# A change to a kernel

A Trainium2 kernel in Tile for eight cores. Each change is traced through the code before it is run; then its result is given, and at the end why.

## The inputs

From the reference program:

~~~python
kernel_name = 'mk_adaln_d1_jaxref_r4_a59ed6'
~~~

The reference program's inputs, by name, type and shape, before any split over the cores:

~~~text
L0_attn_x: bfloat16 [1, 2048, 1024]
L0_attn_A_log: bfloat16 [1024, 16]
L0_attn_D: bfloat16 [1024]
L0_attn_x_proj_w: bfloat16 [64, 1024]
L0_attn_dt_proj_w: bfloat16 [1024, 32]
L0_attn_dt_proj_b: bfloat16 [1024]
L0_ffn_gate_w: bfloat16 [2752, 1024]
L0_ffn_up_w: bfloat16 [2752, 1024]
L0_ffn_down_w: bfloat16 [1024, 2752]
L0_ffn_gate_a: bfloat16 [16, 1024]
L0_ffn_gate_b: bfloat16 [2752, 16]
L0_ffn_up_a: bfloat16 [16, 1024]
L0_ffn_up_b: bfloat16 [2752, 16]
L0_ffn_down_a: bfloat16 [16, 2752]
L0_ffn_down_b: bfloat16 [1024, 16]
L0_c: bfloat16 [1, 1024]
L0_wmod: bfloat16 [1024, 6144]
~~~

## The kernel

This version passes the check below.

~~~python
import concourse.bass as bass
import concourse.tile as tile
from concourse import mybir
from concourse.masks import make_identity
BF = mybir.dt.bfloat16
F32 = mybir.dt.float32
ALU = mybir.AluOpType
ACT = mybir.ActivationFunctionType
AX = mybir.AxisListType
GROUPS = [list(range(8))]
MESH = ("core_a", "core_b", "hbm")
D = 1024
NT = 2048
NS = 16
HO = 344
HS = [128, 128, 88]
EPS = 1e-5
CHUNKS = [512, 512, 512, 256, 256]
DVE_HC = (6, 7, 14, 15)
DVE_HC0 = (0, 1, 2, 3, 6, 7, 8, 9, 12, 13, 14, 15)
def input_shard_spec():
    return {
        "L0_attn_x": (None, MESH, None),
        "L0_attn_A_log": (MESH, None),
        "L0_attn_D": (MESH,),
        "L0_attn_dt_proj_w": (MESH, None),
        "L0_attn_dt_proj_b": (MESH,),
        "L0_ffn_gate_w": (MESH, None),
        "L0_ffn_up_w": (MESH, None),
        "L0_ffn_gate_b": (MESH, None),
        "L0_ffn_up_b": (MESH, None),
        "L0_ffn_down_w": (None, MESH),
        "L0_ffn_down_a": (None, MESH),
    }
def kernel(tc, ins, outs):
    nc = tc.nc
    pid = nc.partition_id()
    x = ins["L0_attn_x"]
    wmod = ins["L0_wmod"]
    out = outs[0]
    cst = tc.tile_pool(name="cst", bufs=1)
    scn = tc.tile_pool(name="scn", bufs=2)
    psp = tc.tile_pool(name="psp", bufs=1, space=bass.MemoryType.PSUM)
    with cst as cst, scn as scn, psp as psp:
        ident = cst.tile([128, 128], BF, name="ident")
        onec = cst.tile([128, 1], BF, name="onec")
        mhalf = cst.tile([128, 1], F32, name="mhalf")
        hn = cst.tile([128, NS, 512], BF, name="hn")
        hTo = cst.tile([128, NT], BF, name="hTo")
        xTo = cst.tile([128, 8, 256], BF, name="xTo")
        dt = cst.tile([128, NT], F32, name="dt")
        Aneg = cst.tile([128, NS], F32, name="Aneg")
        dtb = cst.tile([128, 1], F32, name="dtb")
        gao = cst.tile([128, 1], F32, name="gao")
        sbo = cst.tile([128, 1], F32, name="sbo")
        cbo = cst.tile([128, 1], F32, name="cbo")
        BT = cst.tile([128, 16, NS], BF, name="BT")
        dgD = cst.tile([128, 128], BF, name="dgD")
        gT = cst.tile([128, 8, HO], BF, name="gT")
        uT = cst.tile([128, 8, HO], BF, name="uT")
        dT = cst.tile([128, 3, D], BF, name="dT")
        bc_dram = nc.dram_tensor("bc_dram", [16, 8, 256], BF)
        pro_cm = tc.tile_pool(name="pro", bufs=1)
        pro = pro_cm.__enter__()
        ms_cm = tc.manual_schedule()
        ms_cm.__enter__()
        xn = pro.tile([128, 2, D], BF, name="xn")
        cT = pro.tile([128, 8], BF, name="cT")
        al = pro.tile([128, NS], BF, name="al")
        wm = pro.tile([128, 8, 256], BF, name="wm")
        wx = pro.tile([64, D], BF, name="wx")
        dd = pro.tile([128, 1], BF, name="dd")
        dw = pro.tile([128, 32], BF, name="dw")
        db_ = pro.tile([128, 1], BF, name="db_")
        nc.sync.dma_start(out=xn[:, 0, :], in_=x[0, 0:128, :])
        nc.scalar.dma_start(out=xn[:, 1, :], in_=x[0, 128:256, :])
        nc.sync.dma_start(out=cT[:], in_=ins["L0_c"][0, :].rearrange("(p k) -> p k", p=128))
        nc.scalar.dma_start(out=al[:], in_=ins["L0_attn_A_log"][:, :])
        nc.sync.dma_start(out=wx[:], in_=ins["L0_attn_x_proj_w"][:, :])
        nc.sync.dma_start(out=wm[:], in_=wmod[:, bass.ds(pid * 256, 256)].rearrange("(p k) c -> p k c", p=128))
        nc.sync.dma_start(out=dw[:], in_=ins["L0_attn_dt_proj_w"][:, :])
        nc.sync.dma_start(out=db_[:], in_=ins["L0_attn_dt_proj_b"][:].rearrange("(p o) -> p o", o=1))
        nc.sync.dma_start(out=dd[:], in_=ins["L0_attn_D"][:].rearrange("(p o) -> p o", o=1))
        p = {"raw": [], "la": []}
        p["gub"] = pro.tile([128, 2, 3, 112], BF, name="gub")
        nc.gpsimd.memset(p["gub"][:], 0.0)
        for nm in ("gate", "up"):
            t = pro.tile([128, 3, D], BF, name="raw_" + nm)
            nc.gpsimd.memset(t[64:128, 2, :], 0.0)
            p["raw"].append(t)
        def raw_load(j):
            nm = ("gate", "up")[j]
            t = p["raw"][j]
            src = ins[f"L0_ffn_{nm}_w"]
            if j == 1:
                nc.vector.memset(t[0:1, :, 0:1], 0.0)
            for h in range(3):
                if j == 0 and h == 1:
                    return
                nc.sync.dma_start(out=t[:HS[h], h], in_=src[128 * h:128 * h + HS[h], :])
        def raw_rest():
            t = p["raw"][0]
            src = ins["L0_ffn_gate_w"]
            nc.vector.memset(t[0:1, 1:3, 0:1], 0.0)
            for h in range(1, 3):
                nc.sync.dma_start(out=t[:HS[h], h], in_=src[128 * h:128 * h + HS[h], :])
        def lora_load(j):
            nm = ("gate", "up")[j]
            src = ins[f"L0_ffn_{nm}_b"]
            nc.sync.dma_start(out=p["gub"][:, j, 0:2, 96:112], in_=src[0:256, :].rearrange("(k p) r -> p k r", p=128))
            nc.sync.dma_start(out=p["gub"][0:88, j, 2, 96:112], in_=src[256:344, :])
            nc.sync.dma_start(out=p["raw"][j][96:112, 2, :], in_=ins[f"L0_ffn_{nm}_a"][:, :])
        lora_load(0)
        wg = pro.tile([128, 4, 8, 128], BF, name="wg")
        nc.sync.dma_start(out=wg[:, 0], in_=wmod[:, bass.ds(pid * 128 + 2048, 128)].rearrange("(p k) c -> p k c", p=128))
        raw_load(0)
        lora_load(1)
        make_identity(nc, ident[:])
        nc.vector.memset(onec[:], 1.0 / 1024)
        nc.vector.memset(mhalf[:], -0.5)
        warm = pro.tile([128, 512], BF, name="warm")
        nc.vector.memset(warm[:], 0.0)
        junk = psp.tile([128, 512], F32, name="junk", tag="z", bufs=1)
        def spin(n):
            for _ in range(n):
                nc.tensor.matmul(junk[:], warm[:, 0:128], warm[:], start=True, stop=True, skip_group_check=True)
        spin(10)
        def lora_t():
            for j in range(2):
                nc.gpsimd.tensor_copy(p["gub"][0:88, j, 2, 0:88], ident[0:88, 0:88])
            tail = p["tail"] = pro.tile([112, 2, HO], BF, name="tail")
            bp = psp.tile([112, 2, 3, 128], BF, name="bpp", tag="sm")
            for j in range(2):
                for k in range(3):
                    m = HS[k]
                    nc.tensor.transpose(bp[:, j, k, :m], p["gub"][:m, j, k, :], ident[:m, :m])
            for j in range(2):
                nc.scalar.copy(tail[:, j, :], bp[:, j].rearrange("p k t -> p (k t)")[:, :HO])
        def w_in(j, k):
            wp = psp.tile([128, 512], F32, name="wp", tag="gu", bufs=3)
            r = p["raw"][j]
            d = slice(128 * k, 128 * k + 128)
            nc.tensor.matmul(wp[:, :HO], r[0:112, 2, d], p["tail"][:, j, :], start=True, stop=False, skip_group_check=True)
            for h in range(2):
                nc.tensor.matmul(wp[:, 128 * h:128 * h + 128], r[:, h, d], ident[:], start=False, stop=(h == 1), skip_group_check=True)
            p["w", j, k] = wp
        def w_in2(j, k):
            nc.scalar.copy((gT, uT)[j][:, k, :], p["w", j, k][:, :HO])
        xh = pro.tile([128, 2, D], BF, name="xh")
        xhT = pro.tile([128, 8, 256], BF, name="xhT")
        th = pro.tile([128, 8], F32, name="th")
        sc = pro.tile([128, 8], BF, name="sc")
        epst = pro.tile([128, 1], F32, name="epst")
        sqd = pro.tile([128, 1], F32, name="sqd")
        nc.vector.memset(epst[:], EPS)
        nc.scalar.activation(sqd[:], epst[:], ACT.Tanh)
        nc.scalar.activation(th[:], cT[:], ACT.Tanh, scale=0.5)
        nc.scalar.activation(Aneg[:], al[:], ACT.Exp)
        nc.scalar.activation(sqd[:], epst[:], ACT.Sqrt)
        mv = pro.tile([128, 2, 2], F32, name="mv")
        rs = pro.tile([128, 2], F32, name="rs")
        for a in range(2):
            st = pro.tile([128, 2, 6], F32, name="st", tag="st", bufs=2)
            for q in range(2):
                nc.vector.bn_stats(st[:, q, :], xn[:, a, 512 * q:512 * q + 512])
            nc.vector.bn_aggr(mv[:, a], st[:])
            nc.scalar.activation(rs[:, a:a + 1], mv[:, a, 1:2], ACT.Sqrt, bias=epst[:])
        nc.vector.tensor_scalar(th[:], th[:], 0.5, 0.5, ALU.mult, ALU.add)
        nc.vector.tensor_tensor(sc[:], th[:], cT[:], ALU.mult)
        for a in range(2):
            nc.vector.reciprocal(rs[:, a:a + 1], rs[:, a:a + 1])
            nc.vector.tensor_scalar(xh[:, a, :], xn[:, a, :], mv[:, a, 0:1], rs[:, a:a + 1], ALU.subtract, ALU.mult)
        wxT = pro.tile([128, 8, 64], BF, name="wxT")
        wxp = psp.tile([128, 8, 64], BF, name="wxp", tag="gu", bufs=3)
        for k in range(8):
            nc.tensor.transpose(wxp[:, k, :], wx[:, 128 * k:128 * k + 128], ident[0:64, 0:64])
        nc.scalar.copy(wxT[:], wxp[:])
        hps = [psp.tile([128, 4, 2, 128], BF, name="hp", tag="gu", bufs=3) for _ in range(2)]
        mp = psp.tile([128, 2], F32, name="mp", tag="sm")
        for a in range(2):
            for k in range(8):
                nc.tensor.transpose(hps[k // 4][:, k % 4, a, :], xh[:, a, 128 * k:128 * k + 128], ident[:])
            if a == 0:
                for j in range(2):
                    for k in range(8):
                        nc.tensor.matmul(mp[:, j:j + 1], wm[:, k, 128 * j:128 * j + 128], sc[:, k:k + 1], start=(k == 0), stop=(k == 7))
        ms = pro.tile([128, 2], F32, name="ms")
        nc.vector.tensor_copy(ms[:], mp[:])
        raw_rest()
        mg = pro.tile([128, 8, 2], F32, name="mg")
        with tc.collective(replica_groups=GROUPS, shared_outs=[mg[:]], sems=1) as cc:
            inc = cc.remote_dma_broadcast_einops(mg[:], ms[:], remote_sem=cc.sems[0], repeat="R p f -> S p R f")
            cc.wait_inc(cc.sems[0], inc, acquire=[mg[:]])
        for k2 in range(4):
            dst = xhT[:, 2 * k2:2 * k2 + 2, :]
            src = hps[k2 // 2][:, 2 * (k2 % 2):2 * (k2 % 2) + 2].rearrange("p k a t -> p k (a t)")
            if k2 % 2 == 0:
                nc.vector.tensor_copy(dst, src)
            else:
                nc.scalar.copy(dst, src)
        dwp = psp.tile([32, 128], BF, name="dwp", tag="gu", bufs=3)
        nc.tensor.transpose(dwp[:], dw[:], ident[:])
        dwT = pro.tile([32, 128], BF, name="dwT")
        nc.scalar.copy(dwT[:], dwp[:])
        spin(11)
        mall = mg[:].rearrange("p r j -> p (r j)")
        ca1 = pro.tile([128, 8], F32, name="ca1")
        sab = pro.tile([128, 8], BF, name="sab")
        nc.vector.tensor_copy(sab[:], mall[:, 0:8])
        nc.vector.tensor_scalar(ca1[:], mall[:, 8:16], 1.0, None, ALU.add)
        wxs = pro.tile([128, 8, 64], BF, name="wxs")
        for q in range(2):
            k = slice(4 * q, 4 * q + 4)
            nc.vector.tensor_tensor(wxs[:, k], wxT[:, k], ca1[:, k].rearrange("p k -> p k ()").to_broadcast([128, 4, 64]), ALU.mult)
        xb = psp.tile([64, 1], F32, name="xb", tag="sm")
        for k in range(8):
            nc.tensor.matmul(xb[:], wxT[:, k, :], sab[:, k:k + 1], start=(k == 0), stop=(k == 7))
        xpp = psp.tile([64, 256], F32, name="xpp", tag="gu", bufs=3)
        for k in range(8):
            nc.tensor.matmul(xpp[:], wxs[:, k, :], xhT[:, k, :], start=(k == 0), stop=(k == 7))
        xbs = pro.tile([64, 1], F32, name="xbs")
        nc.vector.tensor_copy(xbs[:], xb[:])
        xps = pro.tile([64, 256], BF, name="xps")
        nc.vector.tensor_scalar(xps[:], xpp[:], xbs[:], None, ALU.add)
        raw_load(1)
        spw = pro.tile([128, 1], F32, name="spw")
        nc.scalar.activation(spw[0:64, :], xbs[:], ACT.Softplus)
        xhTo = pro.tile([128, 8, 256], BF, name="xhTo")
        xpd = pro.tile([48, 8, 256], BF, name="xpd")
        with tc.collective(replica_groups=GROUPS, shared_outs=[xhTo[:], xpd[:], bc_dram[:]], sems=3, stream="a") as cc:
            inc0 = cc.remote_dma_broadcast_einops(xhTo[:], xhT[:], remote_sem=cc.sems[2], rearrange="R p S f -> S p R f")
            inc = cc.remote_dma_broadcast_einops(xpd[:], xps[0:48, :], remote_sem=cc.sems[0], repeat="R p f -> S p R f")
            inc2 = cc.remote_dma_broadcast_einops(bc_dram[:], xps[48:64, :], remote_sem=cc.sems[1], repeat="R p f -> S p R f")
            cc.wait_inc(cc.sems[2], inc0, acquire=[xhTo[:]])
            cc.wait_inc(cc.sems[0], inc, acquire=[xpd[:]])
            cc.wait_inc(cc.sems[1], inc2, acquire=[bc_dram[:]])
        nc.gpsimd.tensor_scalar(Aneg[:], Aneg[:], -1.0, None, ALU.mult)
        nc.gpsimd.tensor_copy(dtb[:], db_[:])
        gp_ = psp.tile([128, 1], F32, name="gap", tag="sm")
        for k in range(8):
            nc.tensor.matmul(gp_[:], wg[:, 0, k, :], sc[:, k:k + 1], start=(k == 0), stop=(k == 7))
        lora_t()
        for k in range(0, 2):
            w_in(0, k)
            w_in2(0, k)
        def clamp(dst, src, n, half):
            sg = pro.tile([128, 8], F32, name="sg", tag="sg", bufs=2)
            nc.vector.tensor_scalar(sg[:, :n], src, 0.0, None, ALU.is_ge)
            nc.vector.tensor_scalar(sg[:, :n], sg[:, :n], 2.0 * half, -1.0 * half, ALU.mult, ALU.add)
            ng = pro.tile([128, 8], F32, name="ng", tag="ng", bufs=2)
            nc.vector.tensor_scalar(ng[:, :n], src, -1.0, 0.25, ALU.mult, ALU.max)
            nc.vector.tensor_tensor(dst, src, ng[:, :n], ALU.max)
            nc.vector.tensor_tensor(dst, dst, sg[:, :n], ALU.mult)
        T0 = [sum(CHUNKS[:c]) for c in range(len(CHUNKS))]
        us, uts = {}, {}
        def make_u(c):
            t0, T = T0[c], CHUNKS[c]
            u = scn.tile([128, 512], BF, name="u", tag="u")
            nc.vector.scalar_tensor_tensor(u[:, :T], dt[:, t0:t0 + T], gao[:], hTo[:, t0:t0 + T], ALU.mult, ALU.mult)
            us[c] = u
        def make_ut(c):
            nb = CHUNKS[c] // 128
            utp = psp.tile([128, 4, 128], BF, name="utp", tag="sm")
            for b in range(nb):
                nc.tensor.transpose(utp[:, b, :], us[c][:, 128 * b:128 * b + 128], ident[:])
            ut = scn.tile([128, 4, 128], BF, name="ut", tag="ut")
            (nc.scalar.copy if c else nc.vector.tensor_copy)(ut[:, :nb], utp[:, :nb])
            uts[c] = ut
        gas = pro.tile([128, 1], F32, name="gas")
        nc.vector.tensor_copy(gas[:], gp_[:])
        clamp(gao[:], gas[:], 1, 1.0)
        gaD = pro.tile([128, 1], F32, name="gaD")
        nc.vector.tensor_tensor(gaD[:], gao[:], dd[:], ALU.mult)
        nc.vector.tensor_scalar(dgD[:], ident[:], gaD[:], None, ALU.mult)
        sao = pro.tile([128, 2], F32, name="sao")
        nc.vector.tensor_copy(sao[:, 0:1], mall[:, bass.ds(pid, 1)])
        nc.vector.tensor_scalar(sao[:, 1:2], mall[:, bass.ds(pid + 8, 1)], 1.0, None, ALU.add)
        xf = xhTo[:].rearrange("p r t -> p (r t)")
        def modulate(q):
            nc.vector.tensor_scalar(hTo[:, 512 * q:512 * q + 512], xf[:, 512 * q:512 * q + 512], sao[:, 1:2], sao[:, 0:1], ALU.mult, ALU.add)
        modulate(0)
        xd = xpd[:].rearrange("p r t -> p (r t)")
        dps = [psp.tile([128, 512], F32, name="dp", tag=t_, bufs=3) for t_ in ("b", "b", "b", "gu")]
        for q in range(4):
            nc.tensor.matmul(dps[q][:], dwT[:], xd[0:32, 512 * q:512 * q + 512], start=True, stop=True)
            nc.scalar.activation(dt[:, 512 * q:512 * q + 512], dps[q][:], ACT.Softplus, bias=dtb[:])
        btps = []
        for q in range(2):
            btp = psp.tile([128, 8, NS], BF, name="btp", tag="gu", bufs=3)
            for b in range(8):
                t_ = (8 * q + b) * 128
                nc.tensor.transpose(btp[:, b, :], xd[32:48, t_:t_ + 128], ident[32:48, 32:48])
            btps.append(btp)
        nc.vector.tensor_copy(BT[:, 0:8, :], btps[0][:])
        make_u(0)
        make_ut(0)
        nc.vector.tensor_copy(BT[:, 8:16, :], btps[1][:])
        for q in range(1, 4):
            modulate(q)
        xTp = pro.tile([128, 8, 256], BF, name="xTp")
        xps_ = {}
        def x_tr(k2):
            hp = psp.tile([128, 2, 2, 128], BF, name="hp2", tag="gu", bufs=3)
            for k in range(2):
                for a in range(2):
                    nc.tensor.transpose(hp[:, k, a, :], xn[:, a, 256 * k2 + 128 * k:256 * k2 + 128 * k + 128], ident[:])
            xps_[k2] = hp
        def x_ev(k2):
            nc.scalar.copy(xTp[:, 2 * k2:2 * k2 + 2, :], xps_[k2][:].rearrange("p k a t -> p k (a t)"))
        def x_exchange():
            with tc.collective(replica_groups=GROUPS, shared_outs=[xTo[:]], sems=1, stream="a") as cc:
                inc = cc.remote_dma_broadcast_einops(xTo[:], xTp[:], remote_sem=cc.sems[0], rearrange="R p S f -> S p R f")
                cc.wait_inc(cc.sems[0], inc, acquire=[xTo[:]])
        bcv = bc_dram[:].rearrange("k r t -> k (r t)")
        NCH = len(CHUNKS)
        T0 = [sum(CHUNKS[:c]) for c in range(NCH)]
        events = []
        state = {"ffn": None}
        def at(t, fn):
            events.append((t, len(events), fn))
        def run_until(t):
            while events:
                events.sort(key=lambda e: (e[0], e[1]))
                if events[0][0] > t:
                    return
                events.pop(0)[2]()
        dgs, cts, ans, hcs, zs = {}, {}, {}, {}, {}
        def load_c(c, q):
            t0, T = T0[c], CHUNKS[c]
            ct = scn.tile([128, 4, 512], BF, name="Ct", tag="Ct", bufs=4)
            nc.sync.dma_start(out=ct[:, :, :T], in_=bcv[4 * q:4 * q + 4, t0:t0 + T].rearrange("n t -> () n t").to_broadcast([128, 4, T]))
            cts[c, q] = ct
        def make_dg0(q):
            for b in range(CHUNKS[0] // 128):
                if q == 0:
                    dgs[0, b] = scn.tile([128, NS, 128], BF, name="db", tag="db", bufs=8)
                nc.gpsimd.affine_select(out=dgs[0, b][:, 4 * q:4 * q + 4, :], in_=BT[:, b, 4 * q:4 * q + 4].rearrange("p n -> p n ()").to_broadcast([128, 4, 128]), pattern=[[0, 4], [-1, 128]], base=0, channel_multiplier=1, compare_op=ALU.is_equal, fill=0.0)
        def make_dg(c, b):
            db = scn.tile([128, NS, 128], BF, name="db", tag="db", bufs=8)
            nc.gpsimd.affine_select(out=db[:], in_=BT[:, T0[c] // 128 + b, :].rearrange("p n -> p n ()").to_broadcast([128, NS, 128]), pattern=[[0, NS], [-1, 128]], base=0, channel_multiplier=1, compare_op=ALU.is_equal, fill=0.0)
            dgs[c, b] = db
        def exp_(c, n):
            t0, T = T0[c], CHUNKS[c]
            an = scn.tile([128, 512], F32, name="an", tag="an", bufs=7)
            nc.scalar.activation(an[:, :T], dt[:, t0:t0 + T], ACT.Exp, scale=Aneg[:, n:n + 1])
            ans[c, n] = an
        bps = {}
        def mul_b(c, n):
            nb = CHUNKS[c] // 128
            bp = psp.tile([128, 512], F32, name="bp", tag="b", bufs=3)
            for b in range(nb):
                nc.tensor.matmul(bp[:, 128 * b:128 * b + 128], uts[c][:, b, :], dgs[c, b][:, n, :], start=True, stop=True, skip_group_check=True)
            bps[c, n] = bp
        def scan_(c, n):
            T = CHUNKS[c]
            init = hn[:, n, CHUNKS[c - 1] - 1:CHUNKS[c - 1]] if c else 0.0
            nc.vector.tensor_tensor_scan(hn[:, n, :T], ans[c, n][:, :T], bps[c, n][:, :T], init, ALU.mult, ALU.add)
        def mul_c(c, n):
            T = CHUNKS[c]
            ct = cts[c, n // 4]
            if n in (DVE_HC if c else DVE_HC0):
                if n % 2:
                    hc = scn.tile([128, 2, 512], BF, name="hcv", tag="hcv", bufs=2)
                    nc.vector.tensor_tensor(hc[:, :, :T], hn[:, n - 1:n + 1, :T], ct[:, n % 4 - 1:n % 4 + 1, :T], ALU.mult)
                    hcs[c, n - 1], hcs[c, n] = hc[:, 0, :T], hc[:, 1, :T]
            else:
                hc = scn.tile([128, 512], BF, name="hc", tag="hc", bufs=6)
                nc.gpsimd.tensor_tensor(hc[:, :T], hn[:, n, :T], ct[:, n % 4, :T], ALU.mult)
                hcs[c, n] = hc[:, :T]
        def sum_z(c, n):
            t0, T = T0[c], CHUNKS[c]
            nb = T // 128
            if n == 0:
                zs[c] = psp.tile([128, 512], F32, name="z", tag="z", bufs=1)
            z = zs[c]
            nc.tensor.matmul(z[:, :T], ident[:], hcs[c, n], start=(n == 0), stop=False, skip_group_check=True)
            if n == NS - 1:
                nc.tensor.matmul(z[:, :T], dgD[:], hTo[:, t0:t0 + T], start=False, stop=False, skip_group_check=True)
                nc.tensor.matmul(z[:, :T], ident[:], xTo[:].rearrange("p r t -> p (r t)")[:, t0:t0 + T], start=False, stop=True, skip_group_check=True)
        def plan_ffn(c, now):
            ffn = state["ffn"]
            T = CHUNKS[c]
            t0 = T0[c]
            nb = T // 128
            f = T / 512
            z = zs[c]
            v = {}
            def stats():
                x1 = ffn.tile([128, 512], BF, name="x1", tag="x1", bufs=3)
                sq = ffn.tile([128, 512], BF, name="sq", tag="sq", bufs=1)
                nc.scalar.copy(x1[:, :T], z[:, :T])
                nc.scalar.activation(sq[:, :T], z[:, :T], ACT.Square)
                sp = psp.tile([128, 4, 2], F32, name="sp", tag="sm")
                for b in range(nb):
                    nc.tensor.matmul(sp[:, b, 0:1], x1[:, 128 * b:128 * b + 128], onec[:], start=True, stop=True, skip_group_check=True)
                    nc.tensor.matmul(sp[:, b, 1:2], sq[:, 128 * b:128 * b + 128], onec[:], start=True, stop=True, skip_group_check=True)
                v["x1"], v["sp"] = x1, sp
            def stats2():
                ss = ffn.tile([128, 4, 2], F32, name="ss", tag="ss", bufs=2)
                nc.vector.tensor_copy(ss[:, :nb], v["sp"][:, :nb])
                sg = ffn.tile([128, 64], F32, name="sg", tag="sg", bufs=2)
                sg = sg[:, :16 * nb].rearrange("p (r b f) -> p r b f", r=8, b=nb)
                with tc.collective(replica_groups=GROUPS, shared_outs=[sg], sems=1, stream="s") as cc:
                    inc = cc.remote_dma_broadcast_einops(sg, ss[:, :nb], remote_sem=cc.sems[0], repeat="R p b f -> S p R b f")
                    cc.wait_inc(cc.sems[0], inc, acquire=[sg])
                v["sg"] = sg
            def norm1():
                sr = ffn.tile([128, 4, 2], F32, name="sr", tag="sr", bufs=1)
                nc.vector.tensor_reduce(sr[:, :nb], v["sg"].rearrange("p r b f -> p b f r"), AX.X, ALU.add)
                m2 = ffn.tile([128, 4], F32, name="m2", tag="m2", bufs=1)
                nc.vector.tensor_tensor(m2[:, :nb], sr[:, :nb, 0], sr[:, :nb, 0], ALU.mult)
                rn = ffn.tile([128, 4], F32, name="rn", tag="rn", bufs=1)
                nc.vector.scalar_tensor_tensor(m2[:, :nb], sr[:, :nb, 1], EPS, m2[:, :nb], ALU.add, ALU.subtract)
                nc.gpsimd.tensor_tensor(rn[:, :nb], m2[:, :nb], mhalf[:].to_broadcast([128, nb]), ALU.pow)
                v["sr"], v["rn"] = sr, rn
            def norm2():
                sr, rn = v["sr"], v["rn"]
                rnb = ffn.tile([128, 2, 4], BF, name="rnb", tag="rnb", bufs=1)
                nc.vector.tensor_copy(rnb[:, 0, :nb], rn[:, :nb])
                nc.vector.scalar_tensor_tensor(rnb[:, 1, :nb], sr[:, :nb, 0], -1.0, rn[:, :nb], ALU.mult, ALU.mult)
                rb = psp.tile([128, 512], F32, name="rb", tag="gu", bufs=3)
                nb_ = psp.tile([128, 512], F32, name="nb", tag="gu", bufs=3)
                for j, ps in enumerate((rb, nb_)):
                    for b in range(nb):
                        nc.tensor.matmul(ps[:, 128 * b:128 * b + 128], rnb[:, j, b:b + 1].to_broadcast([128, 128]), ident[:], start=True, stop=True, skip_group_check=True)
                v["rb"], v["nb"] = rb, nb_
            def norm3():
                h2 = ffn.tile([128, 512], BF, name="h2", tag="h2", bufs=2)
                t1 = ffn.tile([128, 512], F32, name="t1", tag="t1", bufs=1)
                nc.vector.tensor_tensor(t1[:, :T], v["x1"][:, :T], v["rb"][:, :T], ALU.mult)
                nc.vector.tensor_tensor(t1[:, :T], t1[:, :T], v["nb"][:, :T], ALU.add)
                nc.scalar.activation(h2[:, :T], t1[:, :T], ACT.Identity, bias=sbo[:], scale=cbo[:])
                v["h2"] = h2
            def gather():
                ha = ffn.tile([128, 8 * 512], BF, name="ha", tag="ha", bufs=2)
                ha = ha[:, :8 * T].rearrange("p (r t) -> p r t", r=8)
                with tc.collective(replica_groups=GROUPS, shared_outs=[ha], sems=1, stream="h") as cc:
                    inc = cc.remote_dma_broadcast_einops(ha, v["h2"][:, :T], remote_sem=cc.sems[0], repeat="R p f -> S p R f")
                    cc.wait_inc(cc.sems[0], inc, acquire=[ha])
                v["ha"] = ha
                v["hid"] = ffn.tile([128, 3, 512], BF, name="hid", tag="hid", bufs=2)
            def mm(k3, W, key):
                m, c0 = HS[k3], 128 * k3
                ps = psp.tile([128, 512], F32, name="g" + key, tag="gu", bufs=3)
                for k in range(8):
                    nc.tensor.matmul(ps[:m, :T], W[:, k, c0:c0 + m], v["ha"][:, k, :], start=(k == 0), stop=(k == 7))
                v[key, k3] = ps
            def act_g(k3):
                m = HS[k3]
                tn = ffn.tile([128, 512], BF, name="tn", tag="tn", bufs=2)
                nc.scalar.activation(tn[:m, :T], v["g", k3][:m, :T], ACT.Tanh, scale=0.5)
                nc.vector.scalar_tensor_tensor(tn[:m, :T], tn[:m, :T], 1.0, v["g", k3][:m, :T], ALU.add, ALU.mult)
                v["t", k3] = tn
            def act_u(k3):
                m = HS[k3]
                uu = ffn.tile([128, 512], BF, name="uu", tag="uu", bufs=2)
                nc.scalar.copy(uu[:m, :T], v["u", k3][:m, :T])
                nc.vector.tensor_tensor(v["hid"][:m, k3, :T], v["t", k3][:m, :T], uu[:m, :T], ALU.mult)
            def down(b, hh):
                if b == 0 and hh == 0:
                    v["pt"] = ffn.tile([128, 4, D], BF, name="pt", tag="pt", bufs=2)
                dp = psp.tile([128, 512], F32, name="dpp", tag="gu", bufs=3)
                for k3 in range(3):
                    m = HS[k3]
                    nc.tensor.matmul(dp[:], v["hid"][:m, k3, 128 * b:128 * b + 128], dT[:m, k3, 512 * hh:512 * hh + 512], start=(k3 == 0), stop=(k3 == 2))
                v["d", b, hh] = dp
            def evac(b, hh):
                nc.scalar.copy(v["pt"][:, b, 512 * hh:512 * hh + 512], v["d", b, hh][:])
            def resid():
                xp_ = psp.tile([128, 4, 128], BF, name="xr", tag="gu", bufs=3)
                for b in range(nb):
                    nc.tensor.transpose(xp_[:, b, :], v["x1"][:, 128 * b:128 * b + 128], ident[:])
                own = v["pt"][:, :nb, bass.ds(pid * 128, 128)]
                nc.vector.tensor_tensor(own, own, xp_[:, :nb], ALU.add)
            def scatter():
                pt = v["pt"][:, :nb]
                ro = ffn.tile([16, 4, D], BF, name="ro", tag="ro", bufs=1)
                ro = ro[:, :nb]
                with tc.collective(replica_groups=GROUPS, shared_outs=[ro], shared_ins=[pt], sems=1, stream="r") as cc:
                    inc = cc.remote_dma_broadcast_einops(ro, pt, remote_sem=cc.sems[0], reduce="R (S i) b f -> S i b f", op=ALU.add)
                    cc.wait_inc(cc.sems[0], inc, acquire=[ro], acquire_for_writing=[pt])
                v["ro"] = ro
            def spread():
                og = ffn.tile([128, 4, D], BF, name="og", tag="og", bufs=1)
                og = og[:, :nb]
                with tc.collective(replica_groups=GROUPS, shared_outs=[og], sems=1, stream="o") as cc:
                    inc = cc.remote_dma_broadcast_einops(og, v["ro"], remote_sem=cc.sems[0], repeat="R i b f -> S (R i) b f")
                    cc.wait_inc(cc.sems[0], inc, acquire=[og])
                v["og"] = og
            def store():
                nc.sync.dma_start(out=out[0, t0:t0 + T, :].rearrange("(b p) d -> p b d", p=128), in_=v["og"])
            stats()
            at(now + 3.3, stats2)
            at(now + 6.8, norm1)
            at(now + 8.5, norm2)
            at(now + 9.8, norm3)
            at(now + 12.0, gather)
            t = max(now + 14.5 + 2.9 * f, state.get("pe", 0.0))
            q = 2.9 * f
            for k3 in range(3):
                at(t, lambda k3=k3: mm(k3, gT, "g"))
                at(t + q, lambda k3=k3: act_g(k3))
                at(t + q, lambda k3=k3: mm(k3, uT, "u"))
                at(t + 2 * q, lambda k3=k3: act_u(k3))
                t += 2 * q
            t += 1.2
            for b in range(nb):
                for hh in range(2):
                    at(t, lambda b=b, hh=hh: down(b, hh))
                    at(t + 1.2, lambda b=b, hh=hh: evac(b, hh))
                    t += 1.1
            state["pe"] = t
            at(t + 0.5, resid)
            t = max(t + 2.0, state.get("ro", 0.0))
            at(t, scatter)
            t += 2.5 + 5.8 * f
            t = max(t, state.get("og", 0.0))
            at(t, spread)
            state["ro"] = t + 0.1
            t += 2.0 + 2.9 * f
            at(t, store)
            state["og"] = t + 0.1
        def late_loads():
            for j in range(1, 4):
                nc.sync.dma_start(out=wg[:, j], in_=wmod[:, bass.ds(pid * 128 + 2048 + 1024 * j, 128)].rearrange("(p k) c -> p k c", p=128))
            rawd = p["rawd"] = pro.tile([128, 8, HO], BF, name="rawd")
            nc.sync.dma_start(out=rawd[:], in_=ins["L0_ffn_down_w"][:, :].rearrange("(k p) h -> p k h", p=128))
            lda = p["lda"] = pro.tile([16, HO], BF, name="lda")
            nc.sync.dma_start(out=lda[:], in_=ins["L0_ffn_down_a"][:, :])
            ldb = p["ldb"] = pro.tile([128, 8, 16], BF, name="ldb")
            nc.sync.dma_start(out=ldb[:], in_=ins["L0_ffn_down_b"][:, :].rearrange("(k p) r -> p k r", p=128))
        def late_mod():
            lp = psp.tile([128, 3], F32, name="lp", tag="sm")
            for j in range(3):
                for k in range(8):
                    nc.tensor.matmul(lp[:, j:j + 1], wg[:, j + 1, k, :], sc[:, k:k + 1], start=(k == 0), stop=(k == 7))
            p["lp"] = lp
        def late_mod2():
            lms = pro.tile([128, 3], F32, name="lms")
            nc.vector.tensor_copy(lms[:], p["lp"][:])
            nc.vector.tensor_copy(sbo[:], lms[:, 0:1])
            nc.vector.tensor_scalar(cbo[:], lms[:, 1:2], 1.0, None, ALU.add)
            gbo = pro.tile([128, 1], F32, name="gbo")
            clamp(gbo[:], lms[:, 2:3], 1, 0.5)
            gba = p["gba"] = pro.tile([128, 8, 1], F32, name="gba")
            with tc.collective(replica_groups=GROUPS, shared_outs=[gba[:]], sems=1, stream="c") as cc:
                inc = cc.remote_dma_broadcast_einops(gba[:], gbo[:], remote_sem=cc.sems[0], repeat="R p f -> S p R f")
                cc.wait_inc(cc.sems[0], inc, acquire=[gba[:]])
        def late_mod3():
            dgb = p["dgb"] = pro.tile([128, 8, 128], BF, name="dgb")
            for k in range(8):
                nc.vector.tensor_scalar(dgb[:, k, :], ident[:], p["gba"][:, k, :], None, ALU.mult)
            dbT = p["dbT"] = pro.tile([16, 8, 128], BF, name="dbT")
            for q in range(2):
                dbp = psp.tile([16, 4, 128], F32, name="dbp", tag="gu", bufs=3)
                for k in range(4):
                    nc.tensor.matmul(dbp[:, k, :], p["ldb"][:, 4 * q + k, :], dgb[:, 4 * q + k, :], start=True, stop=True, skip_group_check=True)
                nc.scalar.copy(dbT[:, 4 * q:4 * q + 4, :], dbp[:])
        def w_out(h, q):
            m = HS[h]
            wp = psp.tile([128, 512], F32, name="wp2", tag="gu", bufs=3)
            nc.tensor.matmul(wp[:m, :], p["lda"][:, 128 * h:128 * h + m], p["dbT"][:, 4 * q:4 * q + 4, :].rearrange("p k t -> p (k t)"), start=True, stop=False, skip_group_check=True)
            for k in range(4):
                nc.tensor.matmul(wp[:m, 128 * k:128 * k + 128], p["rawd"][:, 4 * q + k, 128 * h:128 * h + m], p["dgb"][:, 4 * q + k, :], start=False, stop=(k == 3), skip_group_check=True)
            p["wd", h, q] = wp
        def w_out2(h, q):
            m = HS[h]
            nc.scalar.copy(dT[:m, h, 512 * q:512 * q + 512], p["wd", h, q][:m, :])
        def plan_prep():
            late_loads()
            units = [(w_in, w_in2, (0, k)) for k in range(2, 8)] + [(w_in, w_in2, (1, k)) for k in range(8)]
            units += [(x_tr, x_ev, (k2,)) for k2 in range(4)]
            t = 0.5
            for f1, f2, args in units:
                at(t, lambda f1=f1, args=args: f1(*args))
                at(t + 1.6, lambda f2=f2, args=args: f2(*args))
                t += 0.8
            at(t + 2.0, x_exchange)
            at(12.0, late_mod)
            at(13.0, late_mod2)
            at(18.0, late_mod3)
            t = 19.0
            for h in range(3):
                for q in range(2):
                    at(t, lambda h=h, q=q: w_out(h, q))
                    at(t + 1.2, lambda h=h, q=q: w_out2(h, q))
                    t += 0.8
        steps = [(c, n) for c in range(NCH) for n in range(NS)]
        LAG = 3
        now = 0.0
        zdone = 0
        def flush_z(upto):
            nonlocal zdone
            while zdone < upto:
                c, n = steps[zdone]
                sum_z(c, n)
                zdone += 1
                if n == NS - 1:
                    if state["ffn"] is None:
                        run_until(25.5)
                        pro_cm.__exit__(None, None, None)
                        ffn_cm = tc.tile_pool(name="ffn", bufs=1, reuse_waits="tile")
                        state["cm"], state["ffn"] = ffn_cm, ffn_cm.__enter__()
                    plan_ffn(c, now)
        def step(g, c, n):
            nonlocal now
            d = (1.25 if c == 0 else 1.75) * CHUNKS[c] / 512
            run_until(now)
            if g in (2, 5):
                make_dg0(2 if g == 2 else 3)
            if c + 1 < NCH:
                nbn = CHUNKS[c + 1] // 128
                if n == 4:
                    make_u(c + 1)
                if n == 6:
                    make_ut(c + 1)
                when = (3, 6, 9, 12) if c else (7, 9, 11, 13)
                if n in when[:nbn]:
                    make_dg(c + 1, when.index(n))
                if n % 4 == 2:
                    load_c(c + 1, n // 4)
            if g + 4 < len(steps):
                exp_(*steps[g + 4])
            flush_z(g + 1 - LAG if n >= LAG or c == 0 else (16 * c if n >= 1 else 16 * c - 2))
            scan_(c, n)
            if g + 2 < len(steps):
                mul_b(*steps[g + 2])
            mul_c(c, n)
            now += d
        make_dg0(0)
        make_dg0(1)
        for q in range(4):
            load_c(0, q)
        plan_prep()
        for g in range(4):
            exp_(*steps[g])
        mul_b(*steps[0])
        mul_b(*steps[1])
        for g, (c, n) in enumerate(steps):
            step(g, c, n)
        flush_z(len(steps))
        run_until(1e9)
        state["cm"].__exit__(None, None, None)
        ms_cm.__exit__(None, None, None)
~~~

## The check

Each version is built for the chip and then run in the instruction-level simulator with its race detector on. The run must end, and the outputs must be finite and agree with the reference within bounds. A version can fail by a data race, a semaphore race, a deadlock, NaN or inf, wrong values, a read of memory that it has not written, or a refusal by the build. The simulator fills memory that was never written with NaN and refuses most reads of bytes that still belong to an earlier tile. Tile gives a tile its slot at its first write; tiles of one tag take their slots in the order in which the code first writes them, while other ready work may be reordered; a deadlock over slots is found when the kernel is built.

## Change 1, to the kernel above

~~~diff
--- before.py
+++ after.py
@@ -390,11 +390,14 @@
                 sq = ffn.tile([128, 512], BF, name="sq", tag="sq", bufs=1)
                 nc.scalar.copy(x1[:, :T], z[:, :T])
                 nc.scalar.activation(sq[:, :T], z[:, :T], ACT.Square)
+                v["x1"], v["sq"] = x1, sq
+            def stats1():
+                x1, sq = v["x1"], v["sq"]
                 sp = psp.tile([128, 4, 2], F32, name="sp", tag="sm")
                 for b in range(nb):
                     nc.tensor.matmul(sp[:, b, 0:1], x1[:, 128 * b:128 * b + 128], onec[:], start=True, stop=True, skip_group_check=True)
                     nc.tensor.matmul(sp[:, b, 1:2], sq[:, 128 * b:128 * b + 128], onec[:], start=True, stop=True, skip_group_check=True)
-                v["x1"], v["sp"] = x1, sp
+                v["sp"] = sp
             def stats2():
                 ss = ffn.tile([128, 4, 2], F32, name="ss", tag="ss", bufs=2)
                 nc.vector.tensor_copy(ss[:, :nb], v["sp"][:, :nb])
@@ -490,8 +493,9 @@
             def store():
                 nc.sync.dma_start(out=out[0, t0:t0 + T, :].rearrange("(b p) d -> p b d", p=128), in_=v["og"])
             stats()
-            at(now + 3.3, stats2)
-            at(now + 6.8, norm1)
+            at(now + 1.7, stats1)
+            at(now + 3.4, stats2)
+            at(now + 6.9, norm1)
             at(now + 8.5, norm2)
             at(now + 9.8, norm3)
             at(now + 12.0, gather)
@@ -571,20 +575,18 @@
             units = [(w_in, w_in2, (0, k)) for k in range(2, 8)] + [(w_in, w_in2, (1, k)) for k in range(8)]
             units += [(x_tr, x_ev, (k2,)) for k2 in range(4)]
             t = 0.5
-            for f1, f2, args in units:
+            wo = [(w_out, w_out2, (h, q)) for h in range(3) for q in range(2)]
+            late = 6.5
+            at(late, late_mod)
+            at(late + 1.0, late_mod2)
+            at(late + 5.0, late_mod3)
+            for f1, f2, args in units[-4:] + units[:10] + wo + units[10:-4]:
+                if f1 is w_out:
+                    t = max(t, late + 6.5)
                 at(t, lambda f1=f1, args=args: f1(*args))
-                at(t + 1.6, lambda f2=f2, args=args: f2(*args))
-                t += 0.8
-            at(t + 2.0, x_exchange)
-            at(12.0, late_mod)
-            at(13.0, late_mod2)
-            at(18.0, late_mod3)
-            t = 19.0
-            for h in range(3):
-                for q in range(2):
-                    at(t, lambda h=h, q=q: w_out(h, q))
-                    at(t + 1.2, lambda h=h, q=q: w_out2(h, q))
-                    t += 0.8
+                at(t + 1.3, lambda f2=f2, args=args: f2(*args))
+                t += 0.75
+            at(6.0, x_exchange)
         steps = [(c, n) for c in range(NCH) for n in range(NS)]
         LAG = 3
         now = 0.0
~~~

### Trace

1. The diff, hunk by hunk.
 - `stats` keeps the two Scalar reads of `z`. A new `stats1` holds the `sp` matmuls (PSUM tag "sm", one slot), and `v["sq"]` carries the handle.
 - `stats1` is placed at now+1.7, `stats2` goes from 3.3 to 3.4 and `norm1` from 6.8 to 6.9.
 - `plan_prep` reorders the units: four `x_tr`, ten `w_in`, six `w_out`, four `w_in`, with spacing 0.75 and evacuation lag 1.3 (PSUM tag "gu", three slots). `late_mod` moves to 6.5, `late_mod2` to 7.5, `late_mod3` to 11.5, and `x_exchange` to 6.0 (stream "a"; the gate collective uses "c").

2. Names and handles in `stats1`. `v["x1"], v["sq"] = x1, sq` is set inside `stats()`, which `plan_ffn` calls before any event fires. `sp` is then set under `v["sp"] = sp`, and `stats2` reads it at a later time. `norm3` and `resid` still find `v["x1"]`. The operands are the same ones: bf16 SBUF inputs and an fp32 PSUM output. Each write precedes its read.

3. Can another "sm" tile come between `sp` and its reader? That could be a cycle, so the times matter.
 `plan_ffn(c, now)` is reached by `flush_z` at step n=1 of chunk c+1, since n=0 asks only for `16*c-2`. With 512 columns a step is 1.75: n=2 starts at +1.75 and n=3 at +3.5. `stats1` therefore runs at n=2 and `stats2` at n=3, while `make_ut` comes at n=6.
 With 256 columns a step is 0.875: n=3 starts at +1.75, n=5 at +3.5 and n=6 at +4.375. `stats1` runs at n=3 and `stats2` at n=5, and `run_until(now)` stands at the head of the step. The last chunk has no `make_ut` after it. No tile of the tag falls between.

4. `sq` has one slot and its readers now come later. The next `sq` write is in the next chunk's `stats()`, a whole chunk after `stats1`. For chunk 3, planned at (4,1), `stats1` runs at (4,3), and chunk 4's `stats()` comes only in the final `flush_z`. The `z` slot is not held longer, because both its readers remain in `stats()` and the next `sum_z` comes at n≥3. `norm1` at +6.9 lands on +7.0 for both step sizes, exactly where +6.8 landed.

5. The unit times by hand. `units` has 6+8+4 = 18 entries.
 - `units[-4:]`: `x_tr` at 0.5, 1.25, 2.0, 2.75, with `x_ev` at 1.8, 2.55, 3.3, 4.05.
 - `units[:10]`: (0,2..7) and (1,0..3) at 3.5 to 10.25, the last evacuation at 11.55.
 - `wo`: t = max(11.0, 13.0) = 13.0, through 16.75, the last evacuation at 18.05.
 - `units[10:-4]`: (1,4..7) at 17.5 to 19.75, the last evacuation at 21.05.
 Every k of `gT` and `uT` and every (h, q) of `dT` is covered once. All are below `run_until(25.5)`, which precedes `pro_cm.__exit__`; chunk 0's first `mm` is at 21.75+17.4. No event reaches into a closed `pro` pool.

6. Do more than three "gu" tiles ever stand open? A tile opened at T is evacuated at T+1.3, and the next are at T+0.75 and T+1.5. In program order the second is opened while the first is open, and the third comes after the first's evacuation. So at most two are open. At 11.5 `late_mod3` finds one open `wp` (10.25, evacuated at 11.55); `dbp` for q=0 is evacuated by `nc.scalar.copy` inside the same loop trip before q=1. That makes two again. The earlier "gu" tiles, `btps`, were both copied by DVE before `plan_prep`. For the units and `late_mod3` the tag closes with a slot to spare.

7. `lp` on "sm" against `utp` of chunk 1. Chunk 0 steps are 1.25, so g=5 starts at 6.25 and g=6 at 7.5. Both `late_mod` (6.5) and `late_mod2` (7.5, and `events[0][0] > t` lets equality through) run at the head of g=6. `make_ut(1)` is at n=6 of that same step, after `run_until`. So PE writes `lp`, DVE copies `lms`, then PE writes `utp`. The margin is zero time but the order is fixed by the sort and by the position in `step`; 1.25 times 6 is exact in binary, as are 6.5+1.0 and 7.5.

8. Sources of the earlier late work. `late_loads()` runs first in `plan_prep`, so `wg[:, 1:4]`, `rawd`, `lda` and `ldb` are written in program order before `late_mod` and `w_out`; Tile makes the semaphore waits on those DMAs. They sit on the sync queue ahead of `load_c(1, 0)` at g=2, so a wait for a "Ct" slot cannot hold them. `p["gba"]` is set at 7.5 and read at 11.5 (run at g=10, 12.5); `p["dbT"]` and `p["dgb"]` are set then and read from 13.0.

9. The exchange of x. `xTp` is complete at 4.05 and `x_exchange` runs at g=5. Its target `xTo` has no other writer and is first read by `sum_z(0, 15)`, issued at (1,1) after `acquire=[xTo[:]]`. Does the swap of order between streams "a" and "c" matter? Each is its own `tc.collective` with its own stream, and every core runs the same order, so no core waits on a collective which a peer has placed behind a blocked one. `xTp` comes from Scalar copies of PE transposes issued by g=4, none of which needs the gate collective. The earlier "a" collective has its three `wait_inc` lines before this one in the text. How the stream's semaphores serve two uses is not printed; the pair of uses on "a" itself is not reordered.

10. DVE at g=10 waits for `gba` before scan 10. The senders need `gbo`, written at g=6 on every core, which depends on `lp` and on nothing after it. GpSimd work before the send (`make_dg0(3)`, `x_exchange`, products up to n=5) depends on `BT`, `xTp`, the peers' own `x_exchange`, earlier scans and `Ct` loads, none of which needs `gba`. There is no cycle, only possible idle time.

11. Weighing. The tightest access is the "sm" slot at g=6, closed by `events[0][0] > t` and by `run_until(now)` before `make_ut`. The second is the `sp` tile, closed by `stats2` falling before n=6 in both step sizes. Space is untouched, as the tiles and tags are the same. The remaining doubt is the internals of the collectives, now issued earlier. The forecast is a pass.

Verdict before the run: it passes the check (chance of passing: 84 in 100).

### Result

The version passed the check.

## Why change 1 passed

A near version read memory that it had not written, or went out of bounds:

~~~text
concourse.bass_interp.WorkerFailure: Worker process crashed during simulation: 1 (exit code 1), 2 (exit code 1), 3 (exit code 1), 4 (exit code 1), 5 (exit code 1), 6 (exit code 1), 7 (exit code 1), 8 (exit code 1)
Worker 1 raised RuntimeError: Attempt to read data for sbuf tensor xTo_115 (id: 11) accessed memory that's uninitialized
(The other workers' errors are in this exception's `raised`, and on stderr.)
~~~

From that version to this one:

~~~diff
--- before.py
+++ after.py
@@ -581,5 +581,5 @@
             at(late + 1.0, late_mod2)
             at(late + 5.0, late_mod3)
-            for f1, f2, args in units[:14] + wo + units[14:]:
+            for f1, f2, args in units[-4:] + units[:10] + wo + units[10:-4]:
                 if f1 is w_out:
                     t = max(t, late + 6.5)
@@ -587,5 +587,5 @@
                 at(t + 1.3, lambda f2=f2, args=args: f2(*args))
                 t += 0.75
-            at(t + 1.5, x_exchange)
+            at(6.0, x_exchange)
         steps = [(c, n) for c in range(NCH) for n in range(NS)]
         LAG = 3
~~~

`xTo` is where the reordering could most easily have broken. Its only reader is the last matmul of `sum_z(0, 15)` and the same line for later chunks. `flush_z` reaches it at step (1,1), after `run_until(now)` with now = 16·1.25 + 1.75 = 21.75. The `run_until(25.5)` that drains the rest stands after `sum_z(c, n)`, so it cannot help. What holds is `at(6.0, x_exchange)`: with `units[-4:]` first, the last `x_ev` is at 4.05, so `xTp` is complete, and the exchange is issued at g=5 (6.25).

In the near version `units[:14] + wo + units[14:]` put the four `x_tr` at 17.5 to 19.75, leaving t = 20.5, and `at(t + 1.5, x_exchange)` fell at 22.0, a quarter unit too late. The matmul was then written before the broadcast. A `wait_inc` executes nothing by default; it holds later reads and writes of `acquire=[xTo[:]]`, not earlier ones, so the earlier matmul did not wait for the arrivals. The message, "xTo_115 ... uninitialized", names the tensor, and the code reads `xTo` on no other line; the same line for later chunks comes after the exchange, so the read is that matmul's. The rule comes from the code's event order and the tool's declaration semantics.

The "sm" and "gu" slots also hold, by the order of events within the steps.

On a chip. No chip run of this version is shown, and a pass in the simulator leaves that open.

The trace in hindsight. The forecast was right. Step 9 decided it: it placed `x_exchange` at g=5 and the first read of `xTo` at (1,1), though it did not compute the deadline, 21.75, which the near version missed. Recounted: unit times to 21.05, "gu" peak of two for the units and `late_mod3`, `late_mod` and `late_mod2` at g=6 before `make_ut(1)`, `stats1`/`stats2` before n=6 for both step sizes. Step 9's point on the stream's semaphores rested on lines not printed, and step 10's placing of the send behind GpSimd work rested on a guess; the passing run shows only that neither point broke this version in the simulator. The trace named no second fault.

To carry over. When events that fill a buffer by a collective are rescheduled in a hand-ordered kernel, compute the program position of the first reader and check that the exchange is issued before it; `wait_inc` holds later accesses to its `acquire` buffers, not earlier ones.
